# A change to a kernel

A Trainium2 kernel in raw Bass. Each change is traced through the code before it is run; then its result is given, and at the end why.

## The inputs

From the reference program:

~~~python
kernel_name = 'mk_perceiver_d2_seqx_r8_b15bf7'
~~~

The reference program's inputs, by name, type and shape:

~~~text
x: float32 [1, 64, 128]
ctx_1024: float32 [1, 6272, 128]
L0_xattn_Wq: float32 [128, 128]
L0_xattn_bq: float32 [128]
L0_xattn_Wk: float32 [128, 128]
L0_xattn_bk: float32 [128]
L0_xattn_Wv: float32 [128, 128]
L0_xattn_bv: float32 [128]
L0_xattn_Wo: float32 [128, 128]
L0_xattn_bo: float32 [128]
L0_attn_Wq: float32 [16, 64, 128]
L0_attn_bq: float32 [16, 64]
L0_attn_Wk: float32 [16, 64, 128]
L0_attn_bk: float32 [16, 64]
L0_attn_Wv: float32 [16, 64, 128]
L0_attn_bv: float32 [16, 64]
L0_attn_proj: float32 [1024, 128]
L0_ffn_router_w: float32 [128, 8]
L0_ffn_w1: float32 [8, 128, 128]
L0_ffn_w2: float32 [8, 128, 128]
L0_ffn_shared_gate_up: float32 [128, 256]
L0_ffn_shared_down: float32 [128, 128]
L0_ffn_shared_gate_w: float32 [128, 1]
L1_xattn_Wq: float32 [128, 128]
L1_xattn_bq: float32 [128]
L1_xattn_Wk: float32 [128, 128]
L1_xattn_bk: float32 [128]
L1_xattn_Wv: float32 [128, 128]
L1_xattn_bv: float32 [128]
L1_xattn_Wp: float32 [128, 128]
L1_xattn_bp: float32 [128]
L1_xattn_q_gamma: float32 [8]
L1_xattn_q_beta: float32 [8]
L1_xattn_k_gamma: float32 [8]
L1_xattn_k_beta: float32 [8]
L1_attn_qkv_w: float32 [384, 128]
L1_attn_qkv_b: float32 [384]
L1_attn_proj_w: float32 [128, 128]
L1_attn_proj_b: float32 [128]
L1_ffn_gate_w: float32 [128, 32]
L1_ffn_shared_gate_w: float32 [128, 256]
L1_ffn_shared_up_w: float32 [128, 256]
L1_ffn_shared_down_w: float32 [256, 128]
L1_ffn_routed_gate_w: float32 [32, 128, 256]
L1_ffn_routed_up_w: float32 [32, 128, 256]
L1_ffn_routed_down_w: float32 [32, 256, 128]
~~~

## The kernel

This version passes the check below. Parts that the changes do not touch are left out, as marked.

~~~python
from contextlib import ExitStack
import numpy as np
import concourse.bass as bass
from concourse import mybir
F32 = mybir.dt.float32
F32R = mybir.dt.float32r
U32 = mybir.dt.uint32
# ... lines 8 to 13 stand in the diff
S = 6272
H = 16
DH = D // H
NG = 4
HG = H // NG
GC = HG * DH
GQ = HG * T
# ... lines 21 to 23 left out
CW = BT * P
AUG = DH + 1
SH = 16
SD = 64
NP_ = SH // 2
E0, E1 = 8, 32
F0, F1 = 128, 256
# ... lines 31 to 36 stand in the diff
KC = [(0, 2), (2, 4), (4, 7), (7, 10), (10, NB)]
CTX_PIECES = [0, 512, 1536, 3072, 4608, S]
MAXN = 2 * NB
KEYS_AHEAD = 6
STEPS_OF_GROUP = [[0]] + [[b, b + 1] for b in range(1, NB, 2)]
MAX_BANKS = (4, 5, 7)
PROBS = 3
# ... lines 44 to 76 left out
    at = c + KEYS_AHEAD
    return range(done[at - 1] if at else 0, done[at] if c + 1 < NB else NB)
def v_bank(l, c):
    return 2 + c % 2 if l == 0 else c % 4
def width(c):
    return min(CW, S - c * CW)
def tiles(i):
# ... lines 84 to 99 stand in the diff
    return sum(w for _, _, w in PACKS[pack])
NEAR = (3 * S - words("tail1")) // EW
assert (E1 - NEAR) * EW <= words("first") + words("early") + words("late")
def perceiver(nc, ctxT, packs, experts, out):
    with ExitStack() as ctx:
        def sb(name, shape, dt=F32):
            return ctx.enter_context(nc.sbuf_tensor(name, shape, dt))
        def sem(name):
            return ctx.enter_context(nc.semaphore(name))
        ps = ctx.enter_context(nc.psum_tensor("ps", [P, 8, 512], F32))
        arena = sb("arena", [P, 3 * S])
        ctx_sb, khi, klo = arena[:, 0:S], arena[:, S:2 * S], arena[:, 2 * S:3 * S]
        kst = sb("kst", [P, 2, S], F32R)
        qst = sb("qst", [P, NG, GQ], F32R)
        vaug = sb("vaug", [P, NT, H, AUG])
        prob = sb("prob", [P, PROBS, BT * GQ])
        w0 = sb("w0", [P, words("first") + words("early") + words("late")])
# ... lines 117 to 123 stand in the diff
        y = sb("y", [T, D])
        yT2 = sb("yT2", [P, 2 * T])
        attT = sb("attT", [P, T])
        avsb = sb("avsb", [P, GQ])
        eps_col = sb("eps_col", [P, 1])
        mx = sb("mx", [P, 2, NB])
        mneg = sb("mneg", [P, 2])
        mhl = sb("mhl", [P, 2, 2])
        st6 = sb("st6", [T, 6])
        mv = sb("mv", [T, 2])
        lnv = sb("lnv", [T, 1])
        rstd = sb("rstd", [T, 1])
        stat = sb("stat", [P, 4 * 16])
        idx8 = sb("idx8", [P, 8], U32)
        view = {}
        late_at = words("first") + words("early")
        base = {"first": (w0, 0), "early": (w0, words("first")), "late": (w0, late_at), "const": (consts, 0), "rows": (rows, 0),
                "small1": (small1, 0), "raw1": (w0, late_at),
                "tail1": (arena, NEAR * EW)}
        for pack, items in PACKS.items():
            t, at = base[pack]
            for name, r, w in items:
                view[name] = t[0:r, at:at + w]
# ... lines 147 to 156 stand in the diff
        s1_qk, s1_r = scratch[0:T, 0:2 * D], scratch[0:T, 2 * D:6 * D]
        s1_v = sa_k[0:T, 0:H * AUG].rearrange("p (h a) -> p h a", a=AUG)
        SL = (E0 + 2) // 2
        f0_sig, f0_h, f0_hT = (flat[:, k * SL * F0:(k + 1) * SL * F0] for k in range(3))
        vflat = vaug.rearrange("p t h a -> p (t h a)")
        f1_mask, f1_x, f1_h1 = (vflat[:, k * E1 * T:(k + 1) * E1 * T].rearrange("p (e q) -> p e q", e=E1) for k in range(3))
        f1_he = (f1_x, f1_h1)
        f1_u, f1_sig, f1_h = (flat[0:T, k * 2 * F1:(k + 1) * 2 * F1].rearrange("p (w f) -> p w f", w=2) for k in range(3))
        f1_hT, y2, f1_row = flat[:, 1536:1792], flat[:, 1792:1920], flat[:, 1920:1984]
        def expert(e):
            return arena[:, e * EW:(e + 1) * EW] if e < NEAR else w0[:, (e - NEAR) * EW:(e - NEAR + 1) * EW]
        in_pack = {n: sem("in_" + n) for n in PACKS}
# ... lines 169 to 173 left out
        ones_set = sem("ones_set")
# ... lines 175 to 183 left out
        q_ready = sem("q_ready")
# ... lines 185 to 199 left out
        ln_ps = sem("ln_ps")
        ln_yT = sem("ln_yT")
        once = {}
        def nth(tag):
            return int(tag[2:]) + 1
        def ev(name):
            if name not in once:
# ... lines 207 to 212 stand in the diff
            a, b = b0 * CW, min(b1 * CW, S)
            queue.wait_ge(k_split, l * NB + min(b1, NB))
            queue.wait_ge(ones_set, G % 2 + 1)
            if G >= 2:
                queue.wait_ge(scores_done, NB * (G - 2) + b1)
            for r, src in ((0, khi), (LO_Q, khi), (LO_K, klo)):
                to = HR * p + r
                queue.dma_start(kst[to:to + HC, G % 2, a:b].bitcast(F32),
                                src[g * GC + HC * p:g * GC + HC * (p + 1), a:b]).then_inc(in_stack[G % 2][k][p], 16)
        @block.sync
        def _(sp):
            def load(pack):
                t, at = base[pack]
                rmax = max(r for _, r, _ in PACKS[pack])
                sp.dma_start(t[0:rmax, at:at + words(pack)], packs[pack][0:rmax, :]).then_inc(in_pack[pack], 16)
            def stack(l, g, k):
                stack_half(sp, l, g, k, 0)
            def load_experts(i, e0, e1):
                t, at = (arena, e0 * EW) if e0 < NEAR else (w0, (e0 - NEAR) * EW)
# ... lines 232 to 236 left out
            for i in range(len(in_ctx)):
                ctx_piece(i)
                if i == 0:
                    load("early")
            ahead = 2
            for k in range(len(KC) + ahead):
                if k < len(KC):
                    stack(0, 0, k)
                if k >= ahead:
                    stack(0, 1, k - ahead)
            load("raw1")
            load("rows")
            load("small1")
            for g in (2, 3):
                for k in range(len(KC)):
                    stack(0, g, k)
            sp.wait_ge(ev("l1_weights"), 1)
            load("late")
            for g in range(2):
                for k in range(len(KC)):
                    stack(1, g, k)
# ... lines 258 to 263 left out
            for g in (2, 3):
                for k in range(len(KC)):
                    stack(1, g, k)
# ... lines 267 to 269 left out
                        sp.wait_ge(in_stack[s][k][p], 48 * 4)
            load("tail1")
            load_experts(2, first, NEAR)
            sp.wait_ge(ev("out_ready"), 1)
            sp.dma_start(out, x).then_inc(out_stored, 16)
            sp.wait_ge(out_stored, 16)
        @block.gpsimd
# ... lines 277 to 285 stand in the diff
            for k in range(len(KC) + ahead):
                if k < len(KC):
# ... lines 288 to 293 stand in the diff
            pool.wait_ge(av_done, NG * NB)
            nc.gpsimd.memset(flat[:, 0:1024], 0.0).then_inc(ev("qbd_zero"), 1)
            pool.wait_ge(ev("qbd_zero"), 1)
            for c in range(NB):
                a, b = c * CW, c * CW + width(c)
                pool.wait_ge(k_rstd, c + 1)
                nc.gpsimd.tensor_tensor(klo[:, a:b], klo[:, a:b], khi[:, a:b], ALU.mult).then_inc(k_scaled, 1)
                for k, (_, b1) in enumerate(KC):
                    if c == min(b1 + 2, NB - 1):
                        stack(1, 0, k)
            for g in range(1, NG):
                for k in range(len(KC)):
                    stack(1, g, k)
        @block.scalar
        def _(act):
            n = [0]
            def link(ins):
                n[0] += 1
                ins.then_inc(act_step, 1)
                act.wait_ge(act_step, n[0])
            act.dma_start(consts[:, :], packs["const"]).then_inc(in_pack["const"], 16)
            nc.scalar.preload_act_table_set("natural_log_exp_and_others")
            def v_out(l, c):
                k = tiles(c)
                act.wait_ge(v_proj, l * NB + c + 1)
                nc.scalar.activation(vaug[:, BT * c:BT * c + k, :, 0:DH],
                                     ps[:, v_bank(l, c), 0:k * D].rearrange("p (t h d) -> p t h d", t=k, h=H),
# ... lines 321 to 327 left out
            def keys_until(n):
                for step in range(key_step[0], n):
                    c = step // 2
                    if step % 2 == 0 and c < NB:
                        a, b = c * CW, c * CW + width(c)
                        act.wait_ge(k_proj, NB + c + 1)
                        nc.scalar.activation(klo[:, a:b], ps[:, c % 2, 0:width(c)], ACT.Identity, bias=bk1g[:, 0:1],
                                             scale=view["kgb"][:, 0:1])
# ... lines 336 to 362 left out
            act.wait_ge(in_pack["first"], 16)
# ... lines 364 to 369 left out
            act.wait_ge(ev("l1_weights"), 1)
# ... lines 371 to 399 left out
            act.wait_ge(ev("q1_var"), 1)
            link(nc.scalar.activation(q_b, ps[:, 6, 256:256 + NG * T], ACT.Ln, bias=eps_col[:, 0:1]))
            nc.scalar.activation(q_b, q_b, ACT.Exp, scale=-0.5).then_inc(ev("q1_std"), 1)
# ... lines 403 to 407 left out
            nc.scalar.activation(sa_s[:], sa_s[:], ACT.Exp, scale=DH ** -0.5).then_inc(ev("sa1_exp"), 1)
# ... lines 409 to 420 left out
        def _(dve):
            n = [0]
            def link(ins):
                n[0] += 1
                ins.then_inc(dve_step, 1)
                dve.wait_ge(dve_step, n[0])
            V = nc.vector
            def norm(tag, copies=1):
                link(V.bn_stats(st6[:, :], x))
                V.bn_aggr(mv[:, :], st6[:, :]).then_inc(ln_var, 1)
                dve.wait_ge(ln_var, nth(tag))
                dve.wait_ge(ln_std, nth(tag))
                V.tensor_scalar(y[:, :], x, mv[:, 0:1], rstd[:, 0:1], ALU.subtract, ALU.mult).then_inc(ln_y, 1)
# ... lines 434 to 445 stand in the diff
                bnk = MAX_BANKS[s % 3]
                dve.wait_ge(max_made, slots_before(l) + s + 1)
                if kind == "shift":
                    for p in range(2):
                        r = HR * p + SHIFT
                        last = V.tensor_copy(qst[r:r + 2, g, p * P:(p + 1) * P], ps[r:r + 2, bnk, p * P:(p + 1) * P])
                    last.then_inc(shift_ready, 1)
# ... lines 453 to 463 left out
            def shift(reads):
                dve.wait_ge(max_read, reads)
                link(V.tensor_reduce(mneg[:, :], mx[:, :, :], AX, ALU.max))
                link(V.tensor_scalar(mneg[:, :], mneg[:, :], -1.0, None, ALU.mult))
# ... lines 468 to 475 left out
            def keys_until(n):
                for c in range(key_step[0], min(n, NB)):
                    a, b = c * CW, c * CW + width(c)
                    dve.wait_ge(k_scaled, c + 1)
                    V.tensor_scalar(khi[:, a:b].bitcast(F32R), klo[:, a:b], view["kgb"][:, 1:2], None,
                                    ALU.add).then_inc(k_full, 1)
                    dve.wait_ge(k_full, NB + c + 1)
                    V.scalar_tensor_tensor(klo[:, a:b], klo[:, a:b], view["kgb"][:, 1:2], khi[:, a:b],
                                           ALU.add, ALU.subtract).then_inc(k_split, 1)
                    key_step[0] = c + 1
            def split(c):
                a, b = c * CW, c * CW + width(c)
                dve.wait_ge(k_full, c + 1)
                V.scalar_tensor_tensor(klo[:, a:b], ps[:, c % 2, 0:width(c)], view["bk0"], khi[:, a:b],
                                       ALU.add, ALU.subtract).then_inc(k_split, 1)
            def cross(l):
# ... lines 492 to 499 left out
                for n, slots in enumerate(STEP_SLOTS):
# ... lines 501 to 503 left out
                    if j == 0 and g >= 1:
                        copy_acc(G0 + g - 1)
                    if l == 0 and g == NG - 1 and j == 1:
                        dve.wait_ge(ev("l1_wkps"), 1)
                        V.tensor_copy(wk1c[:, :], ps[:, 7, 0:D])
                        V.tensor_copy(bk1c[:, :], ps[:, 7, D:D + 1])
# ... lines 510 to 516 stand in the diff
                o = ps[0:T, 6, GQ:GQ + H * AUG].rearrange("p (h a) -> p h a", a=AUG)
                link(V.reciprocal(stat[0:T, 0:H], o[:, :, DH]))
                att = y[:, :].rearrange("p (h a) -> p h a", a=DH)
                link(V.tensor_tensor(att, o[:, :, 0:DH], stat[0:T, 0:H].unsqueeze(2).to_broadcast([T, H, DH]), ALU.mult))
                V.tensor_tensor(y[:, :], y[:, :], bv, ALU.add).then_inc(ev(f"{tag}_att"), 1)
                link(V.tensor_tensor(x, x, bo, ALU.add))
                dve.wait_ge(ev(f"{tag}_attps"), 1)
                V.tensor_copy(attT[:, :], ps[:, 6, 0:T]).then_inc(ev(f"{tag}_attT"), 1)
                dve.wait_ge(ev(f"{tag}_proj"), 1)
                link(V.tensor_tensor(x, ps[0:T, 6, 128:256], x, ALU.add))
            def shifted_scores(tag):
# ... lines 528 to 530 left out
                link(V.tensor_reduce(stat[:, 0:8], scores3, AX, ALU.max))
                V.tensor_tensor(s3, scores3, stat[:, 0:8].unsqueeze(2).to_broadcast([P, 8, T]),
                                ALU.subtract).then_inc(ev(f"{tag}_shifted"), 1)
            def turned(tag, half):
                dve.wait_ge(ev(f"{tag}_pT"), half + 1)
                V.tensor_copy(sa_pT[0:T, half * 512:(half + 1) * 512], ps[0:T, 4 + half, :]).then_inc(ev(f"{tag}_pTs"), 1)
            V.memset(eps_col[:, :], EPS).then_inc(ev("eps_set"), 1)
# ... lines 538 to 551 stand in the diff
            dve.wait_ge(in_pack["rows"], 16)
            cross_out(0, view["bv0"], view["bo0"], "x0")
            norm("ln1")
            dve.wait_ge(ev("qbd_zero"), 1)
            dve.wait_ge(ev("sa0_q"), 1)
            q3 = sa_q[:].rearrange("p (j c) -> p j c", j=NP_)
            for hh in range(2):
                r = slice(64 * hh, 64 * hh + 64)
                V.tensor_tensor(q3[r, :, r], ps[r, 4, :].rearrange("p (j q) -> p j q", q=T),
                                view["bqa"][r].unsqueeze(2).to_broadcast([64, NP_, T]), ALU.add)
            V.tensor_tensor(sa_k[:].rearrange("p (j q) -> p j q", q=T), ps[:, 5, :].rearrange("p (j q) -> p j q", q=T),
                            view["bka"].unsqueeze(2).to_broadcast([P, NP_, T]), ALU.add).then_inc(ev("sa0_qk"), 1)
# ... lines 564 to 567 left out
            link(V.tensor_reduce(stat[:, 8:16], s3, AX, ALU.add))
            link(V.reciprocal(stat[:, 8:16], stat[:, 8:16]))
            V.tensor_tensor(s3, s3, stat[:, 8:16].unsqueeze(2).to_broadcast([P, 8, T]),
                            ALU.mult).then_inc(ev("sa0_probs"), 1)
# ... lines 572 to 575 left out
            V.tensor_tensor(sa_k[:].rearrange("p (h q) -> p h q", h=SH), ps[:, 6, :].rearrange("p (h q) -> p h q", h=SH),
                            view["bva"].unsqueeze(2).to_broadcast([P, SH, T // 2]), ALU.add).then_inc(ev("sa0_zT"), 1)
            dve.wait_ge(ev("sa0_proj"), 1)
            link(V.scalar_tensor_tensor(x, ps[0:T, 7, 0:D], SD ** -0.5, x, ALU.mult, ALU.add))
# ... lines 580 to 584 left out
            V.tensor_scalar(stat[:, 8:9], stat[:, 24:25], -1.0, None, ALU.mult).then_inc(ev("ffn0_negmax"), 1)
# ... lines 586 to 588 left out
            link(V.scalar_tensor_tensor(stat[:, 40:48], view["iota"][:, 0:E0], stat[:, 33:34], stat[:, 40:48],
                                        ALU.is_equal, ALU.add))
            dve.wait_ge(ev("ffn0_exp"), 1)
            link(V.reciprocal(stat[:, 9:10], stat[:, 9:10]))
            link(V.tensor_scalar(stat[:, 9:10], stat[:, 9:10], 0.5, None, ALU.mult))
            wt = stat[:, 56:56 + SL]
            V.scalar_tensor_tensor(wt[0:T, :], stat[0:T, 0:SL], stat[0:T, 9:10], stat[0:T, 40:40 + SL],
                                   ALU.mult, ALU.mult)
            V.scalar_tensor_tensor(wt[T:P, 0:E0 - SL], stat[T:P, SL:E0], stat[T:P, 9:10], stat[T:P, 40 + SL:48],
                                   ALU.mult, ALU.mult)
            link(V.tensor_scalar(wt[T:P, SL - 2:SL - 1], stat[T:P, 10:11], 0.25, 0.25, ALU.mult, ALU.add))
            dve.wait_ge(ev("ffn0_sig"), 1)
            for k in range(SL):
                r = slice(0, P if k < SL - 1 else T)
                sl = f0_sig[r, k * F0:(k + 1) * F0]
                last = V.tensor_scalar(sl, sl, wt[r, k:k + 1], wt[r, k:k + 1], ALU.mult, ALU.add)
# ... lines 605 to 607 left out
            V.tensor_tensor(f0_h[0:T, up], hid[0:T, up], f0_sig[0:T, up], ALU.mult)
            link(V.tensor_tensor(f0_h[:, 0:(SL - 1) * F0], hid[:, 0:(SL - 1) * F0], f0_sig[:, 0:(SL - 1) * F0], ALU.mult))
            shared = slice((SL - 2) * F0, (SL - 1) * F0)
            V.tensor_tensor(f0_h[T:P, shared], hid[T:P, up], f0_h[T:P, shared], ALU.mult).then_inc(ev("ffn0_h"), 1)
# ... lines 612 to 617 left out
            link(V.tensor_tensor(x, ps[0:T, 4, 0:D], x, ALU.add))
            norm("ln3")
            dve.wait_ge(ev("q1_ps"), 1)
            qa3 = q_a.rearrange("p (g q) -> p g q", g=NG)
            link(V.tensor_tensor(qa3, ps[:, 6, 0:NG * T].rearrange("p (g q) -> p g q", g=NG),
                                 bq1c[:, :].unsqueeze(2).to_broadcast([P, NG, T]), ALU.add))
            V.tensor_tensor(q_b, q_a, q_a, ALU.mult).then_inc(ev("q1_sq"), 1)
            keys_until(NB)
            dve.wait_ge(ev("q1_std"), 1)
# ... lines 627 to 633 stand in the diff
            dve.wait_ge(ev("sa1_qkps"), 1)
            link(V.tensor_tensor(s1_qk, ps[0:T, 4, 0:2 * D], view["bqkv1"][:, 0:2 * D], ALU.add))
            qk = s1_qk.rearrange("p (h a) -> p h a", a=DH)
            r1 = s1_r[:, 0:2 * D].rearrange("p (h a) -> p h a", a=DH)
            r2 = s1_r[:, 2 * D:4 * D].rearrange("p (h a) -> p h a", a=DH)
            half = DH // 2
            V.tensor_tensor(r1, qk, view["cos"].unsqueeze(1).to_broadcast([T, 2 * H, DH]), ALU.mult)
            V.tensor_tensor(r2[:, :, 0:half], qk[:, :, half:DH],
                            view["sin"][:, 0:half].unsqueeze(1).to_broadcast([T, 2 * H, half]), ALU.mult)
            link(V.tensor_tensor(r2[:, :, half:DH], qk[:, :, 0:half],
                                 view["sin"][:, half:DH].unsqueeze(1).to_broadcast([T, 2 * H, half]), ALU.mult))
            V.tensor_tensor(s1_r[:, 0:2 * D], s1_r[:, 0:2 * D], s1_r[:, 2 * D:4 * D], ALU.add).then_inc(ev("sa1_rope"), 1)
            link(V.tensor_tensor(x, x, view["bproj1"], ALU.add))
            dve.wait_ge(ev("sa1_qkT"), 1)
            V.tensor_copy(attT[:, :], ps[:, 7, 0:T])
            for hh in range(2):
                V.tensor_tensor(sa_q[:, hh * 512:(hh + 1) * 512].rearrange("p (h k) -> p h k", k=T),
                                ps[:, 7, T:2 * T].unsqueeze(1).to_broadcast([P, H // 2, T]),
                                view["headmask"][:, hh * H // 2:(hh + 1) * H // 2].unsqueeze(2).to_broadcast([P, H // 2, T]),
                                ALU.mult).then_inc(ev("sa1_qk"), 1)
            V.memset(s1_v[:, :, DH], 1.0)
            dve.wait_ge(ev("sa1_vps"), 1)
            V.tensor_tensor(s1_v[:, :, 0:DH], ps[0:T, 5, 0:D].rearrange("p (h a) -> p h a", a=DH),
                            view["bqkv1"][:, 2 * D:3 * D].rearrange("p (h a) -> p h a", a=DH),
                            ALU.add).then_inc(ev("sa1_vs"), 1)
# ... lines 659 to 661 left out
            o = ps[:, 7, 0:H // 2 * AUG].rearrange("p (j a) -> p j a", a=AUG)
            link(V.reciprocal(stat[:, 0:8], o[:, :, DH]))
            y4 = y[:, :].rearrange("p (j u a) -> p j u a", u=2, a=DH)
            for u in range(2):
                r = slice(64 * u, 64 * u + 64)
                last = V.tensor_tensor(y4[:, :, u, :], o[r, :, 0:DH], stat[r, 0:8].unsqueeze(2).to_broadcast([T, 8, DH]), ALU.mult)
# ... lines 668 to 671 left out
            link(V.tensor_tensor(x, ps[0:T, 6, 128:256], x, ALU.add))
# ... lines 673 to 682 left out
            for e in range(E1):
                V.scalar_tensor_tensor(f1_x[:, e, :], f1_row, view["iota"][:, e:e + 1], yT[:, :],
                                       ALU.is_equal, ALU.mult).then_inc(ev("ffn1_x"), 1)
            dve.wait_ge(ev("top1_tanh"), 1)
            link(V.tensor_scalar(stat[0:T, 10:11], stat[0:T, 8:9], 0.5, 0.5, ALU.mult, ALU.add))
            V.tensor_scalar(stat[0:T, 11:12], stat[0:T, 10:11], 0.5, None, ALU.mult).then_inc(ev("top1_score"), 1)
            link(V.tensor_tensor(stat[0:T, 12:13], stat[0:T, 10:11], stat[0:T, 10:11], ALU.mult))
            dve.wait_ge(ev("shared_tanh"), 1)
            V.tensor_copy(f1_u[:, 1, :], ps[T:P, 5, 0:F1])
            link(V.tensor_scalar(f1_sig[:, 1, :], f1_sig[:, 1, :], 0.5, 0.5, ALU.mult, ALU.add))
            link(V.tensor_tensor(f1_h[:, 1, :], ps[0:T, 5, 0:F1], f1_sig[:, 1, :], ALU.mult))
            V.tensor_tensor(f1_h[:, 1, :], f1_h[:, 1, :], f1_u[:, 1, :], ALU.mult).then_inc(ev("shared_h"), 1)
            EC = 8
            for c in range(E1 // EC):
                es = slice(c * EC, (c + 1) * EC)
                V.tensor_tensor(f1_mask[:, es, :], f1_row.unsqueeze(1).to_broadcast([P, EC, T]),
                                view["iota"][:, es].unsqueeze(2).to_broadcast([P, EC, T]), ALU.is_equal)
# ... lines 700 to 702 left out
            link(V.tensor_scalar(f1_sig[:, 0, :], f1_sig[:, 0, :], 0.5, 0.5, ALU.mult, ALU.add))
            link(V.scalar_tensor_tensor(f1_h[:, 0, :], ps[0:T, 4, 0:F1], stat[0:T, 12:13], f1_sig[:, 0, :],
                                        ALU.mult, ALU.mult))
            V.tensor_tensor(f1_h[:, 0, :], f1_h[:, 0, :], f1_u[:, 0, :], ALU.mult).then_inc(ev("ffn1_h"), 1)
# ... lines 707 to 710 left out
            for a, b in HE_CHUNKS:
                for k in range(2):
                    last = V.tensor_tensor(f1_he[k][:, a:b, :], f1_mask[:, a:b, :],
                                           f1_hT[:, k * T:(k + 1) * T].unsqueeze(1).to_broadcast([P, b - a, T]), ALU.mult)
# ... lines 715 to 718 left out
            V.tensor_tensor(x, ps[0:T, 4, 0:D], x, ALU.add).then_inc(ev("out_ready"), 1)
        @block.tensor
        def _(pe):
            mm = nc.tensor.matmul
            def one(out_, lhsT, rhs, start=True, stop=True):
                return mm(out_, lhsT, rhs, start=start, stop=stop, skip_group_check=True)
# ... lines 725 to 733 left out
            def keep_busy(n):
                for _ in range(n):
                    one(ps[:, 0, 0:2 * P], ident, view["sel"][:, 0:1].to_broadcast([P, 2 * P]))
            def yT_of(tag):
                pe.wait_ge(ln_y, nth(tag))
                nc.tensor.transpose(ps[:, 7, 0:T], y[:, :], ident[0:T, 0:T]).then_inc(ln_ps, 1)
                pe.wait_ge(ln_yT, nth(tag))
            def key_chunk(l, c, w):
# ... lines 742 to 748 left out
                one(ps[:, c % 2, 0:width(c)], w, ctx_sb[:, a:b]).then_inc(k_proj, 1)
            def var_chunk(c):
# ... lines 751 to 754 left out
                one(ps[:, 2 + c % 2, 0:width(c)], view["avg"], khi[:, a:b]).then_inc(k_var, 1)
            def v_chunk(l, c, w):
# ... lines 757 to 759 left out
                for t in range(tiles(c)):
                    a = (BT * c + t) * P
                    last = one(ps[:, v_bank(l, c), t * D:(t + 1) * D], ctx_sb[:, a:a + P], w)
# ... lines 763 to 768 left out
            def max_scores(G, k, p, bnk):
                a, b = k * CW, k * CW + width(k)
                r = slice(HR * p, HR * (p + 1))
                return one(ps[:, bnk, 0:width(k)], qst[r, G % NG, p * P:(p + 1) * P], kst[r, G % 2, a:b])
            def max_slot(l, s):
# ... lines 774 to 780 left out
                if kind == "shift":
                    for p in range(2):
                        r = HR * p + SHIFT
                        last = one(ps[r:r + 2, bnk, p * P:(p + 1) * P], mhl[:, p, :], ident)
# ... lines 785 to 794 left out
            def scores(G, i):
# ... lines 796 to 801 left out
                for t in range(tiles(i)):
                    a = (BT * i + t) * P
                    last = one(dst[:, t * GQ:(t + 1) * GQ], kst[:, G % 2, a:a + P], qst[:, G % NG, :])
                last.then_inc(scores_done, 1)
            def weighted(G, i):
# ... lines 807 to 811 left out
                for p in range(2):
                    for t in range(tiles(i)):
                        h = HG * g + 2 * p
                        last = one(ps[32 * t:32 * t + 2 * AUG, 6, p * P:(p + 1) * P],
# ... lines 816 to 819 left out
            def gather(G):
                g = G % NG
                pe.wait_ge(acc_copied, G + 1)
                for h in range(HG):
                    c = GQ + (HG * g + h) * AUG
                    last = one(ps[0:T, 6, c:c + AUG], avsb[:, h * T:(h + 1) * T],
                               view["sel"][:, (h % 2) * AUG:(h % 2 + 1) * AUG], start=False)
                last.then_inc(o_ready, 1)
            def cross(l):
# ... lines 829 to 832 left out
                for n, slots in enumerate(STEP_SLOTS):
# ... lines 834 to 843 left out
                        weighted(G, i)
                    for s in left:
                        max_slot(l, s)
                    if j == 1 and g >= 1:
                        gather(G0 + g - 1)
                    if l == 0 and g == NG - 1 and j == 1:
                        pe.wait_ge(in_pack["raw1"], 16)
# ... lines 851 to 858 stand in the diff
                gather(G0 + NG - 1)
            def cross_out(w, tag):
                pe.wait_ge(ev(f"{tag}_att"), 1)
                nc.tensor.transpose(ps[:, 6, 0:T], y[:, :], ident[0:T, 0:T]).then_inc(ev(f"{tag}_attps"), 1)
                pe.wait_ge(ev(f"{tag}_attT"), 1)
                one(ps[0:T, 6, 128:256], attT[:, :], w).then_inc(ev(f"{tag}_proj"), 1)
            def causal_mask():
                one(ps[:, 6, :], ident, view["causal"].unsqueeze(1).to_broadcast([P, 8, T]), stop=False)
            def turn_probs(tag, ready, steps=0, busy=0):
                pe.wait_ge(ev(ready), 1)
                for j in range(8):
                    last = nc.tensor.transpose(ps[0:T, 4 + j // 4, (j % 4) * P:(j % 4 + 1) * P], sa_s[:, j * T:(j + 1) * T], ident)
                    if j % 4 == 3:
                        last.then_inc(ev(f"{tag}_pT"), 1)
                keys_until(steps)
                keep_busy(busy)
                pe.wait_ge(ev(f"{tag}_pTs"), 2)
            pe.wait_ge(in_pack["first"], 16)
            key_chunk(0, 0, view["wk0"])
            pe.wait_ge(in_pack["const"], 16)
# ... lines 879 to 886 stand in the diff
                    key_chunk(0, c + KEYS_AHEAD, view["wk0"])
                if c == 0:
                    pe.wait_ge(q_ready, 1)
                if c >= 0:
                    max_pair(0, c)
                for v in v_schedule(c):
                    v_chunk(0, v, view["wv0"])
            pe.wait_ge(v_set, NB)
            pe.wait_ge(v_ones, 1)
            pe.wait_ge(ones_set, 2)
            cross(0)
            keys_until(DONE["out"])
            cross_out(view["wo0"], "x0")
            keys_until(DONE["ln1"])
            yT_of("ln1")
            pe.wait_ge(in_pack["late"], 16)
            for w, bnk in (("wqa", 4), ("wka", 5)):
                for h in range(SH):
                    last = one(ps[64 * (h % 2):64 * (h % 2) + 64, bnk, (h // 2) * T:(h // 2 + 1) * T],
                               view[w][:, h * SD:(h + 1) * SD], yT[:, :])
# ... lines 907 to 910 left out
            for j in range(NP_):
                last = one(ps[:, 6, j * T:(j + 1) * T], sa_q[:, j * P:(j + 1) * P], sa_k[:, j * T:(j + 1) * T],
                           start=False)
            last.then_inc(ev("sa0_scores"), 1)
            for k in range(2):
                last = one(ps[0:T, 4 + k, :], yT[:, :], view["wva"][:, k * 512:(k + 1) * 512])
# ... lines 917 to 920 left out
            for h in range(SH):
                for u in range(2):
                    q0 = (h // 2) * P + (h % 2) * T
                    last = one(ps[64 * u:64 * u + 64, 6, h * (T // 2):(h + 1) * (T // 2)],
# ... lines 925 to 929 left out
            for r in range(NP_):
                last = one(ps[0:T, 7, 0:D], zT[:, r, :], view["proja"][:, r * D:(r + 1) * D],
# ... lines 932 to 935 left out
            one(ps[:, 6, 0:E0 + 1], yT2[:, :], view["router0"]).then_inc(ev("ffn0_logits"), 1)
            hid = ps[:, 4:6, :].rearrange("p a b -> p (a b)")
            for a, b in ((0, 512), (512, SL * F0)):
                for hh in range(2):
                    last = one(hid[64 * hh:64 * hh + 64, a:b], yT[:, :], view["w1"][:, hh * SL * F0 + a:hh * SL * F0 + b])
# ... lines 941 to 943 left out
            nc.tensor.transpose(ps[:, 6, 64:64 + T], f0_h[0:T, (SL - 1) * F0:SL * F0], ident[0:T, 0:T])
            for k in range(SL - 1):
                last = nc.tensor.transpose(ps[:, 7, k * P:(k + 1) * P], f0_h[:, k * F0:(k + 1) * F0], ident)
# ... lines 947 to 949 left out
            for e in range(E0 + 1):
                hh, k = e // SL, e % SL
                last = one(ps[0:T, 4, 0:D], f0_hT[:, k * P + hh * T:k * P + hh * T + T],
                           view["w2"][:, e * D:(e + 1) * D] if e < E0 else view["sdown0"], start=(e == 0), stop=(e == E0))
            last.then_inc(ev("ffn0_y"), 1)
            keys_until(STEPS)
            pe.wait_ge(in_pack["small1"], 16)
            pe.wait_ge(k_sq, NB)
            v_chunk(1, 0, view["wv1"])
# ... lines 959 to 970 stand in the diff
                max_pair(NG, c)
                for v in range(4 + (NB - 4) * c // NB, 4 + (NB - 4) * (c + 1) // NB):
                    v_chunk(1, v, view["wv1"])
            pe.wait_ge(v_set, 2 * NB)
            cross(1)
            keep_busy(2)
            cross_out(view["wp1"], "x1")
            keep_busy(4)
            yT_of("ln4")
            pe.wait_ge(in_pack["tail1"], 16)
            one(ps[0:T, 4, 0:2 * D], yT[:, :], view["wqkv1"][:, 0:2 * D]).then_inc(ev("sa1_qkps"), 1)
            one(ps[0:T, 5, 0:D], yT[:, :], view["wqkv1"][:, 2 * D:3 * D]).then_inc(ev("sa1_vps"), 1)
# ... lines 983 to 985 left out
            for k in range(2):
                last = nc.tensor.transpose(ps[:, 7, k * T:(k + 1) * T], s1_r[:, k * D:(k + 1) * D], ident[0:T, 0:T])
            last.then_inc(ev("sa1_qkT"), 1)
            keep_busy(2)
            for hh in range(2):
                pe.wait_ge(ev("sa1_qk"), hh + 1)
                last = one(ps[64 * hh:64 * hh + 64, 6, :], attT[:, :], sa_q[:, hh * 512:(hh + 1) * 512], start=False)
# ... lines 993 to 996 left out
            for h in range(H):
                hh, j = h // 8, h % 8
                u = 64 * (h % 2)
                last = one(ps[u:u + 64, 7, (h // 2) * AUG:(h // 2 + 1) * AUG], sa_pT[0:T, j * P + hh * T:j * P + hh * T + T],
# ... lines 1001 to 1004 left out
            nc.tensor.transpose(ps[:, 6, 0:T], y[:, :], ident[0:T, 0:T]).then_inc(ev("sa1_oT"), 1)
            pe.wait_ge(ev("sa1_oTs"), 1)
            one(ps[0:T, 6, 128:256], attT[:, :], view["wproj1"]).then_inc(ev("sa1_proj"), 1)
            keep_busy(3)
            yT_of("ln5")
            one(ps[0:T, 6, 0:E1], yT[:, :], view["gate1"]).then_inc(ev("ffn1_logits"), 1)
            keep_busy(2)
            pe.wait_ge(ev("top1_index"), 1)
            one(ps[:, 7, 0:T], stat[0:T, 9:10].to_broadcast([T, P]), ident[0:T, 0:T]).then_inc(ev("index_row"), 1)
            for hh in range(2):
                last = one(ps[64 * hh:64 * hh + 64, 5, 0:F1], yT[:, :], view["sgu1"][:, hh * F1:(hh + 1) * F1])
# ... lines 1016 to 1018 left out
            for e in range(E1):
                pe.wait_ge(ev("ffn1_x"), e + 1)
                for hh in range(2):
                    last = one(ps[64 * hh:64 * hh + 64, 4, 0:F1], f1_x[:, e, :], expert(e)[:, hh * F1:(hh + 1) * F1],
# ... lines 1023 to 1025 left out
            for k in range(2):
                last = nc.tensor.transpose(ps[:, 6, P + k * T:P + (k + 1) * T], f1_h[:, 1, k * P:(k + 1) * P], ident[0:T, 0:T])
            last.then_inc(ev("shared_hT"), 1)
            pe.wait_ge(ev("ffn1_h"), 1)
            for k in range(2):
                last = nc.tensor.transpose(ps[:, 7, P + k * T:P + (k + 1) * T], f1_h[:, 0, k * P:(k + 1) * P], ident[0:T, 0:T])
            last.then_inc(ev("ffn1_hT"), 1)
            pe.wait_ge(ev("shared_hTs"), 1)
            for k in range(2):
                one(ps[64 * k:64 * k + 64, 5, 0:D], f1_hT[:, P + k * T:P + (k + 1) * T], view["sdown1"][:, k * D:(k + 1) * D],
                    start=True, stop=False)
            for e in range(E1):
                for c, (a, b) in enumerate(HE_CHUNKS):
                    if a == e:
                        pe.wait_ge(ev("ffn1_he"), c + 1)
                for k in range(2):
                    last = one(ps[64 * k:64 * k + 64, 5, 0:D], f1_he[k][:, e, :],
                               expert(e)[:, 2 * F1 + k * D:2 * F1 + (k + 1) * D], start=False, stop=(e == E1 - 1))
# ... lines 1044 to 1054 stand in the diff
    same = (head[:, None] == head[None, :]).astype(np.float32) / DH
    cen = np.eye(P, dtype=np.float32) - same
# ... lines 1057 to 1075 stand in the diff
    c["iota"] = np.tile(np.arange(E1, dtype=np.float32), (P, 1))
    half = DH // 2
    freqs = np.float32(1.0) / np.float32(10000.0) ** (np.arange(half, dtype=np.float32) / np.float32(half))
    angle = np.arange(T, dtype=np.float32)[:, None] * freqs[None, :].astype(np.float32)
    cos, sin = np.cos(angle).astype(np.float32), np.sin(angle).astype(np.float32)
    c["cos"] = np.concatenate([cos, cos], axis=1)
    c["sin"] = np.concatenate([-sin, sin], axis=1)
    return c
def _blocks(w, n):
    return w.reshape(n, P, -1).transpose(1, 0, 2).reshape(P, -1)
# ... lines 1086 to 1094 stand in the diff
    for n, m in (("bqa", "bq"), ("bka", "bk")):
        a[n] = i["L0_attn_" + m].reshape(NP_, P).T
    a["bva"] = np.tile(i["L0_attn_bv"].T, (2, 1))
    a["proja"] = _blocks(i["L0_attn_proj"], NP_)
    a["w1"] = np.concatenate([i["L0_ffn_w1"].transpose(1, 0, 2).reshape(P, -1), i["L0_ffn_shared_gate_up"]], axis=1)
    a["w2"] = i["L0_ffn_w2"].transpose(1, 0, 2).reshape(P, -1)
    a["sdown0"] = i["L0_ffn_shared_down"]
    a["router0"] = np.concatenate([i["L0_ffn_router_w"], i["L0_ffn_shared_gate_w"]], axis=1)
    a["x"] = i["x"][0]
    for n, m in (("bv0", "L0_xattn_bv"), ("bo0", "L0_xattn_bo"), ("bv1", "L1_xattn_bv"), ("bp1", "L1_xattn_bp"),
                 ("bproj1", "L1_attn_proj_b"), ("bqkv1", "L1_attn_qkv_b")):
        a[n] = rep(i[m])
# ... lines 1107 to 1113 stand in the diff
    a["sgu1"] = np.concatenate([i["L1_ffn_shared_gate_w"], i["L1_ffn_shared_up_w"]], axis=1)
    a["sdown1"] = _blocks(i["L1_ffn_shared_down_w"], 2)
    packs = {}
    for pack, items in PACKS.items():
        out = np.zeros((P, words(pack)), np.float32)
        at = 0
# ... lines 1120 to 1125 left out
    down = i["L1_ffn_routed_down_w"].reshape(E1, 2, P, D).transpose(2, 0, 1, 3).reshape(P, E1, 2 * D)
    experts = np.concatenate([gate, up, down], axis=2).reshape(P, E1 * EW)
    return np.ascontiguousarray(i["ctx_1024"][0].T), packs, np.ascontiguousarray(experts)
def kernel(**inputs):
    import concourse.bacc as _bacc
    from concourse.bass_utils import run_bass_kernel_spmd as _run
    i = {k: np.asarray(v) for k, v in inputs.items()}
# ... lines 1133 to 1135 left out
    aps = {n: nc.dram_tensor(n, a.shape, mybir.dt.from_np(a.dtype), kind="ExternalInput").ap() for n, a in arrays.items()}
# ... lines 1137 to 1139 left out
    return r.results[0]["out"].reshape(1, T, D)
~~~

## The check

Each version is built for the chip and then run in the instruction-level simulator with its race detector on. The run must end, and the outputs must be finite and agree with the reference within bounds. A version can fail by a data race, a semaphore race, a deadlock, NaN or inf, wrong values, a read of memory that it has not written, or a refusal by the build. The simulator fills memory that was never written with NaN and refuses most reads of bytes that still belong to an earlier tile.

## Change 1, to the kernel above

~~~diff
--- before.py
+++ after.py
@@ -8,6 +8,7 @@
 ALU = mybir.AluOpType
 ACT = mybir.ActivationFunctionType
 AX = mybir.AxisListType.X
+AX2 = mybir.AxisListType.XY
 P = 128
 T = 64
 D = 128
@@ -31,6 +32,8 @@
 EW = 3 * F1
 EPS = 1e-5
 XSCALE = DH ** -0.5
+QROWS = P
+XR = 3 * GC
 HR = 64
 HC = GC // 2
 LO_Q, SHIFT, LO_K = HC, 2 * HC, 3 * HC
@@ -84,16 +87,16 @@
     return min(BT, NT - i * BT)
 HE_CHUNKS = [(0, 2), (2, 8), (8, 16), (16, 24), (24, E1)]
 FIRST = [("wk0", P, D), ("bk0", P, 1)]
-EARLY = [("wv0", P, D), ("wq0x3", P, NG * P), ("bq0x3", P, NG), ("wo0", P, D)]
+EARLY = [("wv0", P, D), ("wq0x3", P, NG * XR), ("bq0x3", XR, NG), ("wo0", P, D)]
 LATE = [("wqa", P, SH * SD), ("wka", P, SH * SD), ("wva", P, SH * SD), ("proja", P, NP_ * D),
         ("bqa", P, NP_), ("bka", P, NP_), ("bva", P, SH),
         ("w1", P, (E0 + 2) * F0), ("w2", P, E0 * D), ("sdown0", P, D), ("router0", P, E0 + 1)]
-CONST = [("ident", P, P), ("avg", P, P), ("sel", P, 2 * AUG), ("fold", P, T), ("hmask", P, HG), ("lowrow", P, 1), ("avgq", P, P),
+CONST = [("ident", P, P), ("avg", P, P), ("sel", P, 2 * AUG), ("fold", P, T),
          ("headmask", P, H), ("causal", P, T), ("iota", P, E1), ("cos", T, DH), ("sin", T, DH),
-         ("qgb", P, 2), ("kgb", P, 2), ("x", T, D)]
+         ("qgb", QROWS, 2), ("kgb", P, 2), ("x", T, D)]
 ROWS = [("bv0", T, D), ("bo0", T, D), ("bv1", T, D), ("bp1", T, D), ("bproj1", T, D), ("bqkv1", T, 3 * D)]
 SMALL1 = [("wv1", P, D), ("wp1", P, D), ("wproj1", P, D), ("gate1", P, E1)]
-RAW1 = [("wk1", P, D), ("wq1", P, D), ("cen", P, P), ("cenq", P, P), ("cen3", P, NG * P), ("bk1", P, 1), ("bq1x3", P, NG)]
+RAW1 = [("wk1", P, D), ("wq1", P, D), ("cen", P, P), ("cen3", P, NG * XR), ("bk1", P, 1), ("bq1x3", XR, NG)]
 TAIL1 = [("wqkv1", P, 3 * D), ("sgu1", P, 2 * F1), ("sdown1", P, 2 * D)]
 PACKS = {"first": FIRST, "early": EARLY, "late": LATE, "const": CONST, "rows": ROWS, "small1": SMALL1, "raw1": RAW1, "tail1": TAIL1}
 def words(pack):
@@ -117,7 +120,10 @@
         consts = sb("consts", [P, words("const")])
         rows = sb("rows", [T, words("rows")])
         small1 = sb("small1", [P, words("small1")])
+        hmask = sb("hmask", [P, HG])
+        lowrow = sb("lowrow", [P, 1])
         wk1c = sb("wk1c", [P, D])
+        rowsof = sb("rowsof", [P, P])
         bk1c = sb("bk1c", [P, 1])
         bk1g = sb("bk1g", [P, 1])
         bq1c = sb("bq1c", [P, NG])
@@ -147,10 +153,10 @@
                 at += w
         ident = view["ident"]
         yT = yT2[:, 0:T]
-        wq1c = view["wq0x3"]
         x = view["x"]
         flat = prob.rearrange("p a b -> p (a b)")
         scratch = flat[:, 2048:3072]
+        wq0s, wq1s = flat[:, 0:NG * P], w0[:, 0:NG * P]
         q_a, q_b = scratch[:, 0:256], scratch[:, 256:512]
         sa_q, sa_k, sa_s = flat[:, 0:1024], flat[:, 1024:1536], flat[:, 1536:2048]
         sa_pT, sa_v = flat[:, 0:1024], scratch[:, 0:1024]
@@ -207,6 +213,12 @@
                 once[name] = sem(name)
             return once[name]
         block = ctx.enter_context(nc.Block())
+        def spread(copy, to, w, n):
+            tv = to[:, 0:n * P].rearrange("k (g s j c) -> k g s j c", g=n, s=2, c=HC)
+            wv = w[:, 0:n * XR].rearrange("k (g u c) -> k g u c", g=n, c=HC)
+            for p in range(2):
+                last = copy(tv[:, :, p], wv[:, :, p].unsqueeze(2).to_broadcast([P, n, HR // HC, HC]))
+            return last
         def stack_half(queue, l, g, k, p):
             G = NG * l + g
             b0, b1 = KC[k]
@@ -277,9 +289,13 @@
         def _(pool):
             def stack(l, g, k):
                 stack_half(pool, l, g, k, 1)
-            for s in range(2):
-                nc.gpsimd.memset(kst[:, s, :].bitcast(F32), 1.0).then_inc(ones_set, 1)
-                pool.wait_ge(ones_set, s + 1)
+            nc.gpsimd.memset(kst[:, 0, :].bitcast(F32), 1.0).then_inc(ones_set, 1)
+            pool.wait_ge(in_pack["const"], 16)
+            spread(nc.gpsimd.tensor_copy, rowsof, ident, 1).then_inc(ev("spread0"), 1)
+            pool.wait_ge(in_pack["early"], 16)
+            spread(nc.gpsimd.tensor_copy, wq0s, view["wq0x3"], NG).then_inc(ev("wq0_spread"), 1)
+            nc.gpsimd.memset(kst[:, 1, :].bitcast(F32), 1.0).then_inc(ones_set, 1)
+            pool.wait_ge(ones_set, 2)
             nc.gpsimd.memset(vaug[:, :, :, DH], 1.0).then_inc(v_ones, 1)
             pool.wait_ge(v_ones, 1)
             ahead = 2
@@ -288,6 +304,9 @@
                     stack(0, 0, k)
                 if k >= ahead:
                     stack(0, 1, k - ahead)
+            pool.wait_ge(in_pack["raw1"], 16)
+            pool.wait_ge(q_ready, 1)
+            spread(nc.gpsimd.tensor_copy, rowsof, view["cen"], 1).then_inc(ev("spread1"), 1)
             for g in (2, 3):
                 for k in range(len(KC)):
                     stack(0, g, k)
@@ -434,12 +453,19 @@
                 dve.wait_ge(ln_ps, nth(tag))
                 V.tensor_copy(yT2[:, 0:copies * T].rearrange("p (c t) -> p c t", t=T),
                               ps[:, 7, 0:T].unsqueeze(1).to_broadcast([P, copies, T])).then_inc(ln_yT, 1)
-            def stack_queries():
-                link(V.tensor_copy(q_b.bitcast(F32R), q_a))
-                link(V.scalar_tensor_tensor(q_a, q_b, view["lowrow"], q_a, ALU.mult, ALU.add))
+            def row_masks():
+                V.tensor_reduce(lowrow[:, 0:1], ident.rearrange("p (s r) -> p s r", s=2)[:, :, LO_Q:LO_Q + HC], AX2, ALU.add, negate=True)
+                heads = ident.rearrange("p (s r h d) -> p s r h d", s=2, h=2, d=DH)
+                for h in range(HG):
+                    V.tensor_reduce(hmask[:, h:h + 1], heads[:, h // 2, :, h % 2, :], AX2, ALU.add)
+                for p in range(2):
+                    V.memset(hmask[HR * p + SHIFT:HR * p + SHIFT + HC, :], 0.0)
+            def stack_queries(q):
+                link(V.tensor_copy(q_b.bitcast(F32R), q))
+                link(V.scalar_tensor_tensor(q_a, q_b, lowrow[:, 0:1], q, ALU.mult, ALU.add))
                 qv = q_a.rearrange("p (g q) -> p g q", g=NG)
                 for h in range(HG):
-                    last = V.tensor_scalar(qst[:, :, h * T:(h + 1) * T], qv, view["hmask"][:, h:h + 1], None, ALU.mult)
+                    last = V.tensor_scalar(qst[:, :, h * T:(h + 1) * T], qv, hmask[:, h:h + 1], None, ALU.mult)
                 last.then_inc(q_ready, 1)
             def max_slot(l, s):
                 kind, g, m = SLOTS[s]
@@ -510,7 +536,7 @@
                         V.tensor_tensor(bk1g[:, :], ps[:, 7, D:D + 1], view["kgb"][:, 0:1], ALU.mult)
                         V.tensor_copy(bq1c[:, :], ps[:, 7, D + 1:D + 1 + NG]).then_inc(ev("l1_wk"), 1)
                         dve.wait_ge(ev("l1_wqps"), 1)
-                        V.tensor_copy(wq1c[:, :], ps[:, 5, :]).then_inc(ev("l1_weights"), 1)
+                        spread(V.tensor_copy, wq1s, ps[:, 5, :], NG).then_inc(ev("l1_weights"), 1)
                 copy_acc(G0 + NG - 1)
             def cross_out(l, bv, bo, tag):
                 dve.wait_ge(o_ready, NG * (l + 1))
@@ -538,14 +564,12 @@
             V.memset(ps[:, 6, :], 0.0).then_inc(zeroed, 1)
             dve.wait_ge(in_pack["const"], 16)
             norm("ln0")
+            row_masks()
             dve.wait_ge(in_pack["first"], 16)
             split(0)
             dve.wait_ge(in_pack["early"], 16)
             dve.wait_ge(ev("q0_ps"), 1)
-            link(V.tensor_tensor(q_a.rearrange("p (g q) -> p g q", g=NG),
-                                 ps[:, 6, 256:256 + NG * T].rearrange("p (g q) -> p g q", g=NG),
-                                 view["bq0x3"].unsqueeze(2).to_broadcast([P, NG, T]), ALU.add))
-            stack_queries()
+            stack_queries(ps[:, 6, 256:256 + NG * T])
             for c in range(1, KEYS_AHEAD):
                 split(c)
             cross(0)
@@ -627,7 +651,7 @@
             link(V.tensor_tensor(q_a, q_a, q_b, ALU.mult))
             link(V.tensor_scalar(q_a, q_a, view["qgb"][:, 0:1], view["qgb"][:, 1:2],
                                  ALU.mult, ALU.add))
-            stack_queries()
+            stack_queries(q_a)
             cross(1)
             cross_out(1, view["bv1"], view["bp1"], "x1")
             norm("ln4")
@@ -851,8 +875,10 @@
                         pe.wait_ge(max_read, READS_OF_LAYER)
                         one(ps[:, 7, 0:D], view["wk1"], view["cen"])
                         one(ps[:, 7, D:D + 1], view["cen"], view["bk1"])
-                        one(ps[:, 7, D + 1:D + 1 + NG], view["cenq"], view["bq1x3"]).then_inc(ev("l1_wkps"), 1)
-                        one(ps[:, 5, :], view["wq1"], view["cen3"]).then_inc(ev("l1_wqps"), 1)
+                        pe.wait_ge(ev("spread1"), 1)
+                        one(ps[:, 7, D + 1:D + 1 + NG], rowsof[0:XR, :],
+                            view["bq1x3"]).then_inc(ev("l1_wkps"), 1)
+                        one(ps[:, 5, 0:NG * XR], view["wq1"], view["cen3"]).then_inc(ev("l1_wqps"), 1)
                     before = here
                 for G, i in before:
                     weighted(G, i)
@@ -879,8 +905,11 @@
             yT_of("ln0")
             pe.wait_ge(in_pack["early"], 16)
             pe.wait_ge(zeroed, 1)
+            pe.wait_ge(ev("spread0"), 1)
+            one(ps[:, 6, 256:256 + NG * T], rowsof[0:XR, :], view["bq0x3"].unsqueeze(2).to_broadcast([XR, NG, T]), stop=False)
+            pe.wait_ge(ev("wq0_spread"), 1)
             for g in range(NG):
-                last = one(ps[:, 6, 256 + g * T:256 + (g + 1) * T], view["wq0x3"][:, g * P:(g + 1) * P], yT[:, :])
+                last = one(ps[:, 6, 256 + g * T:256 + (g + 1) * T], wq0s[:, g * P:(g + 1) * P], yT[:, :], start=False, stop=(g == NG - 1))
             last.then_inc(ev("q0_ps"), 1)
             for c in range(-KEYS_AHEAD, NB):
                 if 0 < c + KEYS_AHEAD < NB:
@@ -959,12 +988,12 @@
             v_chunk(1, 1, view["wv1"])
             yT_of("ln3")
             for g in range(NG):
-                last = one(ps[:, 6, g * T:(g + 1) * T], wq1c[:, g * P:(g + 1) * P], yT[:, :])
+                last = one(ps[:, 6, g * T:(g + 1) * T], wq1s[:, g * P:(g + 1) * P], yT[:, :])
             last.then_inc(ev("q1_ps"), 1)
             pe.wait_ge(k_rstd, NB)
             v_chunk(1, 2, view["wv1"])
             pe.wait_ge(ev("q1_sq"), 1)
-            one(ps[:, 6, 256:256 + NG * T], view["avgq"], q_b).then_inc(ev("q1_var"), 1)
+            one(ps[:, 6, 256:256 + NG * T], view["avg"], q_b).then_inc(ev("q1_var"), 1)
             v_chunk(1, 3, view["wv1"])
             pe.wait_ge(q_ready, 2)
             for c in range(NB):
@@ -1044,11 +1073,6 @@
             last.then_inc(ev("ffn1_d"), 1)
             pe.wait_ge(ev("ffn1_ds"), 1)
             one(ps[0:T, 4, 0:D], view["fold"], y2).then_inc(ev("ffn1_out"), 1)
-def _stacked(w):
-    out = np.zeros((w.shape[0], NG, 2, HR), w.dtype)
-    for r in (0, LO_Q, LO_K):
-        out[:, :, :, r:r + HC] = w.reshape(w.shape[0], NG, 2, HC)
-    return out.reshape(w.shape[0], NG * P)
 def _constants():
     c = {}
     head = np.arange(P) // DH
@@ -1057,19 +1081,11 @@
     c["ident"] = np.eye(P, dtype=np.float32)
     c["avg"] = same
     c["cen"] = cen
-    c["cen3"] = _stacked(cen)
-    row = np.arange(P) % HR
-    piece = row // HC
-    head_q = np.where(piece == SHIFT // HC, -1 - np.arange(P), np.arange(P) // HC * 2 + row % HC // DH)
-    c["avgq"] = (head_q[:, None] == head_q[None, :]).astype(np.float32) / DH
-    c["cenq"] = np.eye(P, dtype=np.float32) - c["avgq"]
+    c["cen3"] = np.concatenate([np.tile(cen[:, g * GC:(g + 1) * GC], (1, 3)) for g in range(NG)], axis=1)
     r = np.arange(P) % 32
     c["sel"] = (r[:, None] == np.arange(2 * AUG)[None, :]).astype(np.float32)
     c["fold"] = (np.arange(P)[:, None] % T == np.arange(T)[None, :]).astype(np.float32)
-    head_row = 2 * (np.arange(P) // HR) + row % HC // DH
-    heads = np.arange(HG)
-    c["hmask"] = ((head_row[:, None] == heads[None, :]) & (piece != SHIFT // HC)[:, None]).astype(np.float32)
-    c["lowrow"] = -(piece == LO_Q // HC).astype(np.float32)[:, None]
+    c["hmask"] = ((np.arange(QROWS)[:, None] % GC) // DH == np.arange(HG)[None, :]).astype(np.float32)
     c["headmask"] = (head[:, None] == np.arange(H)[None, :]).astype(np.float32)
     q, k = np.arange(P)[:, None] % T, np.arange(T)[None, :]
     c["causal"] = np.where(k > q, np.float32(-1e30), np.float32(0)).astype(np.float32)
@@ -1086,9 +1102,10 @@
 def _layout(i):
     a = dict(_constants())
     rep = lambda v: np.broadcast_to(v[None, :], (T, v.shape[0]))
-    b3 = lambda b: _stacked(b[None, :]).reshape(NG, P).T
+    g3 = lambda w: np.concatenate([np.tile(w[:, g * GC:(g + 1) * GC], (1, 3)) for g in range(NG)], axis=1)
+    b3 = lambda b: np.tile(b.reshape(NG, GC).T, (3, 1))
     a["wk0"], a["wv0"], a["wo0"] = i["L0_xattn_Wk"], i["L0_xattn_Wv"], i["L0_xattn_Wo"]
-    a["wq0x3"], a["bq0x3"] = _stacked(i["L0_xattn_Wq"]), b3(i["L0_xattn_bq"])
+    a["wq0x3"], a["bq0x3"] = g3(i["L0_xattn_Wq"]), b3(i["L0_xattn_bq"])
     a["bk0"] = i["L0_xattn_bk"].reshape(P, 1)
     for n, m in (("wqa", "Wq"), ("wka", "Wk"), ("wva", "Wv")):
         a[n] = i["L0_attn_" + m].reshape(SH * SD, D).T
@@ -1107,7 +1124,8 @@
     a["wv1"], a["wp1"] = i["L1_xattn_Wv"].T, i["L1_xattn_Wp"].T
     a["wk1"], a["wq1"] = i["L1_xattn_Wk"], i["L1_xattn_Wq"]
     a["bk1"], a["bq1x3"] = i["L1_xattn_bk"].reshape(P, 1), b3(i["L1_xattn_bq"])
-    a["qgb"] = np.concatenate([_stacked(np.tile(i["L1_xattn_q_" + n], H)[None, :])[0, 0:P, None] for n in ("gamma", "beta")], axis=1)
+    gb = np.stack([np.tile(i["L1_xattn_q_gamma"], H), np.tile(i["L1_xattn_q_beta"], H)], axis=1)
+    a["qgb"] = gb[:QROWS]
     a["kgb"] = np.stack([np.tile(i["L1_xattn_k_gamma"], H), np.tile(i["L1_xattn_k_beta"], H)], axis=1)
     a["wproj1"], a["wqkv1"] = i["L1_attn_proj_w"].T, i["L1_attn_qkv_w"].T
     a["gate1"] = i["L1_ffn_gate_w"]
~~~

### Trace

1. Hunks in order.
- Constants `AX2`, `QROWS`, `XR = 3 * GC`.
- Packs: `wq0x3`, `cen3` narrow to `NG * XR`; `bq0x3`, `bq1x3` to `XR` rows; `hmask`, `lowrow`, `avgq`, `cenq` leave.
- New SBUF tensors `hmask`, `lowrow`, `rowsof`; views `wq0s = flat[:, 0:512]`, `wq1s = w0[:, 0:512]`; `wq1c` goes.
- `spread` helper.
- Pool: `kst` memsets split around two spreads (`spread0`, `wq0_spread`); a third spread (`spread1`) rewrites `rowsof`.
- DVE: `row_masks`, `stack_queries(q)`, spread from bank 5 into `wq1s`; the bias add on bank 6 goes.
- PE: bias matmuls through `rowsof` (banks 7, 6), an accumulation group in bank 6, `wq1s`, `avg` for `avgq`.
- Host: `_stacked` replaced by `g3`, `b3`; `qgb` from `gb[:128]`.

2. Numbers. D=128, H=16: DH=8, HG=4, GC=32, HC=16, HR=64, XR=96, GQ=256. LO_Q=16, SHIFT=32, LO_K=48. Row index is s*64 + j*16 + c.

3. Does `spread` reproduce `_stacked`? `tv` has s=2, c=16, j=128/32=4. `wv` splits 96 columns into u=6 pieces of 16. With `g3`, each group holds its 32 columns three times, so u=0 is channels 0..15 and u=1 is channels 16..31. Copy p=0 fills s=0, j=0..3 with u=0; p=1 fills s=1 with u=1. This equals `_stacked` at j=0,1,3; j=2 (SHIFT rows) now holds a copy where zeros stood. Each operand has three free dims at most, `[P, n, 4, 16]`. All 512 columns (128 for n=1) are written.

4. Bias through `rowsof`. From `ident`: `rowsof[k, s*64+j*16+c]` is 1 when k = s*16+c. `bq0x3[k, g]` is `b[g*32 + k%32]`. The product gives row (s,j,c) the value `b[g*32+s*16+c]`, the right bias; rows 32..95 of `rowsof` are zero, and `bq0x3` rows 0..95 are loaded since `rmax` is 128. From `cen`: the entry `cen[k, s*16+c]` is non-zero only within the head of that channel, k<32, and the pattern is the same for each group, so `bq1c` is the centred bias. K=96 starts at partition 0 on both operands.

5. `avg` for `avgq`. Old `head_q` = (p//16)*2 + (p%16)//8 = p//8 outside SHIFT rows, which is `head`. SHIFT rows now average finite copies. `qgb`: row p takes gamma[p%8], as `_stacked` gave, since 16 and 64 are multiples of 8. SHIFT rows of `q_a` are finite and non-zero in both layers.

6. Are the SHIFT rows removed? `row_masks`: `hmask[p,h]` sums `ident` over s=h//2, all r, head h%2, giving 1 when p//64 = h//2 and (p%16)//8 = h%2: the old `head_row` test. The memsets clear partitions 32..47 and 96..111, both quadrant starts. `lowrow` sums columns 16..31 and 80..95 with `negate=True`, giving -1 on LO_Q rows. So `qst` SHIFT rows get 0, provided the memsets land after the reduces.

7. Neighbours in `row_masks`. Four `tensor_reduce` writes to `hmask[:, h]` are followed by two memsets of `hmask` rows with no `link` or semaphore between them: a same-engine write after write. The Trainium skill, "VectorE: DVE Perf Modes", warns that back-to-back DVE operations are unsafe for read after write without a semaphore; for write after write it does not say. The printed passing code holds no overlapping pair of this kind without `link`: `wt[T:P, 0:3]` against `wt[T:P, 3:4]` is disjoint. Between the h=3 reduce and `V.memset(hmask[32:48, :])` stands no increment or wait, and the bytes overlap. No line orders completion. The later reads of `lowrow` and `hmask` are covered by `link(V.tensor_copy(q_b...))`, a wait on a later DVE instruction.

8. Bank 6 in layer 0. The bias matmul has start=True over columns 256..511, all 128 partitions, after `pe.wait_ge(zeroed, 1)`. It clears the bits and sets them on 256..511. The four start=False matmuls accumulate onto 256+64g. The old code's last start=True left bits set only on 448..511; now 256..511 stay set. `gather` writes `ps[0:T, 6, 256+(4g+h)*9 ...]`, columns 256..399, with start=False. Old: bits clear there, overwrite. New: bits set over query data, so `gather` would add onto q0 unless a first_mm or a re-zero intervenes. The Trainium skill, "PSUM — Partial Sum Buffer", states that a start clears the whole bank on the written quadrants. The start flag of `weighted` (bank 6, quadrants t) and `copy_acc` are left out. In layer 1 the passing code writes `q1_var` to 256..511 with start=True, bits set, before `cross(1)`, so a clearing of bits or data must exist there; whether it also runs in layer 0 is not printed.

9. `stack_queries(ps[:, 6, 256:512])`: each instruction has one PSUM input; `dve.wait_ge(ev("q0_ps"), 1)` precedes. PE waits `q_ready` 1 at c=0, before `cross(0)` touches bank 6.

10. `wq0s` in `flat[:, 0:512]`, `prob` slot 0. PE reads after `wq0_spread`. The first exp into `prob` follows scores, which follow `q_ready` 1, which follows `q0_ps`. Disjoint from `q_a`, `q_b` at 2048..2559. `wq0_spread` sits on the second copy only, as do `spread0` and `spread1`; both copies cover the same partitions on the same Pool cores.

11. `rowsof` rewrite: `pool.wait_ge(q_ready, 1)` follows `q0_ps`, which follows the bias matmul in PE order; `spread0` was awaited by PE before that. `cen` is covered by `in_pack["raw1"]`. No cycle: `load("raw1")` comes before stacks 2 and 3 on SP, and `q_ready` 1 needs only `early`, `const`, `first`.

12. `ones_set`. The wait at 1 between the memsets is gone. Two Pool increments to one semaphore; `stack_half` on SP waits for 1 (slot 0) or 2. Both come from one in-order queue, a Pool instruction completing when all cores finish, and each core works in order, so value 1 is the slot-0 memset.

13. `wq1s = w0[:, 0:512]`. FIRST is 129 words: `wk0` 0..127, `bk0` 128. EARLY: `wv0` 129..256, `wq0x3` 257..640, `bq0x3` 641..644, `wo0` 645..772. So `wq1s` overwrites `wk0`, `bk0`, `wv0`, part of `wq0x3`, and spares `wo0`. The write follows `l1_wqps` in group 3 of `cross(0)`: PE's reads of `wk0`, `wv0` precede in PE order; DVE's `split` reads are awaited by later DVE waits; Pool's read of `wq0x3` precedes `wq0_spread`. ACT's reads of `bk0` are left out. `load("late")` starts at 773. The assert: EARLY shrinks by 128 words; NEAR*768 is subtracted from 32 experts, NEAR = (18816-1152)//768 = 23, need 6912; LATE alone is 4096+32+1280+1024+128+9 = 6569, plus 773 gives 7342. It holds. The expert load's wait is left out.

14. Bank 5 spread reads columns 0..383 as g=4,u=6, all written by the narrowed matmul. SBUF growth: `rowsof` 512 B plus 20 B against 133 const words and 128 `w0` words removed.

15. Weighing. Values, shapes and cross-engine orders close, with step 8 resting on unprinted lines. The one pair left without an ordering line is step 7: reduces and memsets on the same `hmask` bytes, met early, on every schedule. The detector is expected to report it; a pass follows if same-engine write after write counts as ordered.

Verdict before the run: it fails with a data race (chance of passing: 42 in 100).

### Result

The version failed with a data race.

~~~text
RaceCondition: Single-core race (core 0)
WRITE(hmask) without proper synchronization with prior op WRITE(hmask) which is DVE instruction #8, but this WRITE is only synchronized with DVE instructions through #5.
Prior Instruction I-1170 : DVE TensorReduce out=[dt.float32@hmask_set:[[4, 128], [1, 1]]] in=[dt.float32@consts_set:[[598, 128], [16, 4], [1, 8]]] op=AluOpType.add axis=AxisListType.XY 
Current Instruction I-1174 : DVE Memset out=[dt.float32@hmask_set+128:[[4, 16], [1, 4]]] mode=Const constant=0 
~~~

## Trying a fix

Step 7 found this fault. The prior WRITE, I-1170 and DVE instruction #8, is the `h = 0` reduce into `hmask` column 0. The current WRITE, I-1174, is the `p = 0` memset at byte 128, partition 32. Its ordering reaches only #5, so a wait must stand between reduces and memsets.

~~~diff
--- before.py
+++ after.py
@@ -458,5 +458,6 @@
                 heads = ident.rearrange("p (s r h d) -> p s r h d", s=2, h=2, d=DH)
                 for h in range(HG):
-                    V.tensor_reduce(hmask[:, h:h + 1], heads[:, h // 2, :, h % 2, :], AX2, ALU.add)
+                    last = V.tensor_reduce(hmask[:, h:h + 1], heads[:, h // 2, :, h % 2, :], AX2, ALU.add)
+                link(last)
                 for p in range(2):
                     V.memset(hmask[HR * p + SHIFT:HR * p + SHIFT + HC, :], 0.0)
~~~

The `link` on the `h = 3` reduce makes DVE wait for all four reduces before either memset. The memsets touch disjoint partitions, and the first `link` in `stack_queries` orders them before the reads of `hmask`. `link` keeps its own count, so no other wait shifts, and no space is added. The remaining risk is a hidden second fault: the bits left set in bank 6 columns 256 to 511 before `gather`, which rests on left-out start flags. Chance of passing: 85 in 100.

The patched version passed the check.

The run confirms that one `link` after the last reduce orders all four reduces before both memsets; the patched version was not run on a chip. It cures the fault and keeps the whole change. The try's "byte 128" is wrong: the message's `+128` counts elements, and with 4 columns per partition element 128 is the start of partition 32. The bank 6 bits, where the forecast said that it rested on left-out start flags, brought no message. No other printed place needs mending.

## Why change 1 failed

The message decides the rule: two DVE writes to the same bytes count as ordered only when a completion wait or an explicit drain stands between them, not by queue order.

Before the change no DVE line wrote the masks. `hmask` and `lowrow` came finished in the `const` pack, and `dve.wait_ge(in_pack["const"], 16)` ordered that load before every read. Whether the pair would do harm on a chip is unsettled and not run. Step 7's "it does not say" is too strong: the Trainium skill's page "VectorE: DVE Perf Modes" gives a model in which a Vector instruction whose output starts in another quadrant than the last output into that memory starts only when every earlier Vector instruction has finished. By that model the first memset, at partition 32, is held behind the reduces, which start at partition 0, so on a chip the added wait may change nothing; the check still asks for it.

The trace in hindsight. The trace's forecast was right. Step 7 decided it, with "No line orders completion". It singled out the h=3 reduce; the message names the h=0 reduce, which the same memset overlaps.

Some words are too wide, none of them deciding. Step 7's "no overlapping pair of this kind" holds for the DVE at most: the passing `keep_busy` repeats PE writes to `ps[:, 0, 0:2 * P]` with no wait between. Step 5's "as `_stacked` gave" fails on the SHIFT rows, where `_stacked` gave 0. In step 9 the four `V.tensor_scalar` of `stack_queries` have no PSUM input. Step 11's "needs only" omits the first piece of context, since `split(0)` stands before `stack_queries` on the DVE. In step 14 the spread views columns 0..383 but reads only u=0 and u=1.

The result settles step 15's doubt about same-engine write after write. Step 8 rested on the left-out `weighted` and `copy_acc`, step 13 on left-out ACT reads and the expert load's wait, steps 10 and 12 on Pool completion order. The patched version changes none of these, so the simulator finds no fault in them; on a chip they are not run.

To carry over. When host-built constants move into on-chip code that fills a tensor and then overwrites part of it on the Vector engine, check for an increment and wait between the two overlapping writes, as for a read after write.
